# A change to a kernel

A Trainium2 kernel in raw Bass. Each change is traced through the code before it is run; then its result is given, and at the end why.

## The inputs

From the reference program:

~~~python
kernel_name = 'mk_hybrid_d1_jaxref_r8_e87bd2'
~~~

The reference program's inputs, by name, type and shape:

~~~text
L0_attn_a_hidden_state: float32 [1, 1024, 512]
L0_attn_a_wq: float32 [512, 512]
L0_attn_a_bq: float32 [512]
L0_attn_a_wk: float32 [512, 128]
L0_attn_a_bk: float32 [128]
L0_attn_a_wv: float32 [512, 128]
L0_attn_a_bv: float32 [128]
L0_attn_a_wo: float32 [512, 512]
L0_attn_a_bo: float32 [512]
L0_attn_b_scales_q: float32 [4, 4096]
L0_attn_b_scales_k: float32 [4, 1024]
L0_attn_b_scales_v: float32 [4, 1024]
L0_attn_b_scales_o: float32 [32, 512]
L0_attn_b_qw_q: int32 [512, 4096]
L0_attn_b_qw_k: int32 [512, 1024]
L0_attn_b_qw_v: int32 [512, 1024]
L0_attn_b_qw_o: int32 [4096, 512]
L0_ffn_W_base: float32 [512, 512]
L0_ffn_b_base: float32 [512]
L0_ffn_W_router: float32 [8, 512]
L0_ffn_A: float32 [8, 16, 512]
L0_ffn_B: float32 [8, 512, 16]
~~~

## The kernel

This version passes the check below. Parts that the changes do not touch are left out, as marked.

~~~python
from contextlib import ExitStack
import numpy as np
import concourse.bass as bass
from concourse import mybir
P = 128
S = 1024
D = 512
T = S // P
KC = D // P
HALF = S // 2
NH = 32
G = 8
R = NH // G
HD = D // NH
K_PART = (0, 0, 1, 0, 1, 2)
Q_PART = (0, 1, 0, 2, 1, 0)
STACK = HD * len(K_PART)
NEG = 3
KT = S // P
MM = R * (HALF // P) * 2
# ... lines 21 to 24 left out
RING = 3
ITEMS = MM + 3
def max_at(k):
    return k + (k >= 4) + (k >= 12) + (k >= 16)
MAX_OF = {max_at(k): k for k in range(MM)}
# ... lines 30 to 33 left out
NE = 8
# ... lines 35 to 56 left out
def build(nc, x_d, wq_d, bq_d, wk_d, bk_d, wv_d, bv_d, wo_d, bo_d,
# ... lines 58 to 62 left out
    with ExitStack() as ctx:
        def sb(name, shape, dt=F32):
            return ctx.enter_context(nc.sbuf_tensor(name, shape, dt))
        def sem(name):
            return ctx.enter_context(nc.semaphore(name))
# ... lines 68 to 70 left out
        identb = sb("identb", [P, P], BF16)
# ... lines 72 to 82 left out
        def ffn_weights(block):
            parts, at = [], 0
            for n in (KC * D, KC * (NE + ER), D, D):
                parts.append(block[:, at:at + n])
                at += n
            wbT_, raT_ = (w.rearrange("p (k n) -> p k n", k=KC) for w in parts[0:2])
            return wbT_, raT_, parts[2], parts[3]
        wbT, raT, bT, bb = ffn_weights(fw[:])
        wrT, aT = raT[:, :, 0:NE], raT[:, :, NE:]
        def scoped(mem, name, shape, dt=F32):
            return mem.enter_context(nc.sbuf_tensor(name, shape, dt))
        with ExitStack() as mem:
            xT = scoped(mem, "xT", [P, KC, S])
            proj = scoped(mem, "proj", [P, 4 * S])
            wq = proj[:, 0:KC * D].rearrange("p (k n) -> p k n", k=KC)
            wkv = proj[:, KC * D:KC * (D + 2 * P)].rearrange("p (k n) -> p k n", k=KC)
            q32 = proj[:, 3 * S:4 * S]
            pbuf = proj[:].rearrange("p (b n) -> p b n", b=4)
            pieces = scoped(mem, "pieces", [P, 4 * S])
            r32 = pieces[:, 0:S]
            parts = pieces[:, S:4 * S].bitcast(BF16).rearrange("p (b c n) -> p b c n", b=2, c=3)
            oall = pieces[:].rearrange("p (t n) -> p t n", t=T)
            qs = scoped(mem, "qs", [P, NH, S], BF16)
            ks = scoped(mem, "ks", [P, G, S], BF16)
            vx = scoped(mem, "vx", [P, KT, G, VW])
            vcur = scoped(mem, "vcur", [P, KT, VW])
            osb = scoped(mem, "osb", [P, HALF])
            mx = scoped(mem, "mx", [P, 2, MM // 2, 2])
            nm = scoped(mem, "nm", [P, 2, MM // 2])
            mparts = scoped(mem, "mparts", [P, MM // 2, 4], BF16)
# ... lines 113 to 117 left out
        wo = xT[:, 0:2, :].rearrange("p a (b n) -> p (a b) n", b=2)
        raw = xT[:, 2:4, :].rearrange("p a (b n) -> p (a b) n", b=2)
        with ExitStack() as mem:
            xTh, xTl = (scoped(mem, f"xT{c}", [P, KC, S], F16) for c in "hl")
# ... lines 122 to 126 left out
            nmb = scoped(mem, "nmb", [P, R])
            den = scoped(mem, "den", [P, R])
            rden = scoped(mem, "rden", [P, R])
            scoped(mem, "gap", [P, P])
            wh, wl = (scoped(mem, f"w{c}", [P, 2, KC, BW], F16) for c in "hl")
            woh, wol = (scoped(mem, f"wo{c}", [P, 2, R, D], F16) for c in "hl")
            st = scoped(mem, "st", [P, STAGES, BW])
            scale = scoped(mem, "scale", [P, 2, BW])
            cos = scoped(mem, "cosines", [P, T, HALF_D])
            sin = scoped(mem, "sines", [P, T, HALF_D])
            mask = scoped(mem, "mask", [P, P], BF16)
            ftmp = scoped(mem, "ftmp", [P, 4 * D + 16 * T + 8 * P + 4 * NE])
            hl = scoped(mem, "hl", [P, R, 2 * S], F16)
            hlT0 = scoped(mem, "hlT0", [P, R, 2 * (T - 1), P], F16)
            hlT1 = scoped(mem, "hlT1", [P, R, 2 * T, P], F16)
        hlT = (hlT0, hlT1)
# ... lines 143 to 148 stand in the diff
            return (at[:, 0:6 * T].rearrange("p (t n) -> p t n", n=6),
                    at[:, 6 * T:8 * T].rearrange("p (t n) -> p t n", n=2),
                    at[:, 8 * T:14 * T].rearrange("p (n t) -> p n t", t=T))
        def pairs(at):
            return at.rearrange("p (b j n) -> p b j n", b=2, j=2)
        norm_a = norm_views(tmp[:, 2 * D:2 * D + 14 * T])
        norm_b = norm_views(ftmp[:, 4 * D:4 * D + 14 * T])
        norms = (norm_a, norm_b, norm_b, norm_b)
        xh_a = [tmp[:, b * D:b * D + D] for b in range(2)]
        xh_b = [ftmp[:, b * D:b * D + D] for b in range(4)]
        xhs = (xh_a, xh_b, xh_b, xh_b)
        at = 4 * D + 16 * T
        hid, hidT = pairs(ftmp[:, at:at + 4 * P]), pairs(ftmp[:, at + 4 * P:at + 8 * P])
        pick = ftmp[:, at + 8 * P:at + 8 * P + 4 * NE].rearrange("p (j a n) -> p j a n", j=2, a=2)
        def turn_bank(phase, t):
            if phase == 2 and t >= T // 2:
# ... lines 165 to 173 left out
        ps = ctx.enter_context(nc.psum_tensor("ps", [P, 8, 512], F32))
        scratch = nc.dram_tensor("scratch", (5, 3, P, S), BF16, kind="Internal").ap()
# ... lines 176 to 189 left out
        s_wo = sem("s_wo")
        s_cst = sem("s_cst")
        s_raw = sem("s_raw")
        s_rawa = sem("s_rawa")
        s_idb = sem("s_idb")
        s_set = sem("s_set")
        s_bn = sem("s_stats")
        s_st = sem("s_var")
        s_sq = sem("s_sqrt")
        s_xh = sem("s_xh")
        s_lntr = sem("s_lntr")
        s_xt = sem("s_xt")
        s_qk = sem("s_qk")
        s_q32 = sem("s_q32")
        s_r1 = sem("s_r1")
        s_p2 = sem("s_p2")
# ... lines 206 to 211 stand in the diff
        s_we = sem("s_we")
        s_mm = sem("s_mm")
        s_mx = sem("s_mx")
        s_ch = sem("s_ch")
        s_rt = sem("s_rt")
        s_rw = sem("s_rw")
        s_sT = sem("s_sT")
        s_ex = sem("s_ex")
        s_vc = sem("s_vc")
        s_pv = sem("s_pv")
        s_ob = sem("s_ob")
        s_ot = sem("s_ot")
        s_on = sem("s_on")
        s_rec = sem("s_rec")
        s_wom = sem("s_wom")
        s_xa = sem("s_xa")
# ... lines 228 to 287 left out
        def _(sp):
            for t in range(T):
                sp.dma_start(xnat[:, t, :], x_nat[t]).then_inc(s_x[t], 16)
                if t == 0:
                    sp.dma_start(ident[:], ident_d).then_inc(s_cst, 16)
            sp.dma_start(wkv[:, :, 0:P], wk_d.rearrange("(k p) n -> p k n", p=P)).then_inc(s_wqkv, 16)
            sp.dma_start(bqk[:, 0:4], bq_d.rearrange("(j p) -> p j", p=P), allow_slow_non_contiguous=True).then_inc(s_wqkv, 16)
            sp.dma_start(bqk[:, 4:5], bk_d.rearrange("(j p) -> p j", p=P), allow_slow_non_contiguous=True).then_inc(s_wqkv, 16)
            sp.dma_start(wq, wq_d.rearrange("(k p) n -> p k n", p=P)).then_inc(s_wqkv, 16)
            sp.dma_start(wkv[:, :, P:], wv_d.rearrange("(k p) n -> p k n", p=P)).then_inc(s_wqkv, 16)
            sp.dma_start(bv[:], bv_d.partition_broadcast(P)).then_inc(s_wqkv, 16)
            for n, j in enumerate((4, 0, 1, 2, 3)):
                sp.wait_ge(s_p2, n + 1)
                sp.wait_ge(s_p3, n + 1)
                sp.dma_start(scratch[n].rearrange("c p n -> p c n"), parts[:, n % 2]).then_inc(s_scr[n], 16)
# ... lines 303 to 312 stand in the diff
                sp.dma_start(x[:, 2 * b:2 * b + 2, :], x_il[:, b]).then_inc(s_xr, 16)
            sp.dma_start(bo[:], bo_d.partition_broadcast(P)).then_inc(s_xr, 16)
            sp.dma_start(bb, bb_d.partition_broadcast(P)).then_inc(s_xr, 16)
            for r0, n, src, _ in SCALES:
                sp.dma_start(sn[r0:r0 + G, 0:n].rearrange("g (c n) -> g c n", c=KC), src).then_inc(s_sn, 16)
            sp.wait_ge(s_wt, KC)
            sp.dma_start(raw[:, 0, :], a_d.rearrange("e r d -> (e r) d")).then_inc(s_rawa, 16)
            sp.dma_start(raw[0:NE, 1, :], wr_d).then_inc(s_rawa, 16)
            for t in range(KC):
                sp.dma_start(raw[:, 2, t * ER:(t + 1) * ER].rearrange("p (e r) -> p e r", r=RANK),
                             b_d[:, t * P:(t + 1) * P, :].rearrange("e o r -> o e r")).then_inc(s_rawa, 16)
            for i, (r0, n, _, dst) in enumerate(SCALES):
                sp.wait_ge(s_snn, 2 * i + 2)
                sp.dma_start(dst, sn[r0:r0 + G, 0:n].rearrange("g (c n) -> g c n", c=KC)).then_inc(s_sns, 16)
                sp.dma_start(top_d[i:i + 1, :].rearrange("o g -> g o"), top[r0:r0 + G, 0:1],
# ... lines 328 to 349 left out
            def natural(b):
                sp.wait_ge(s_fx, 2 * b + 2)
                for n in (2 * b, 2 * b + 1):
                    for f in range(2):
                        sp.dma_start(xnat[f:P:2, n, :],
                                     x[HALF // 8 * (n % 2):HALF // 8 * (n % 2) + HALF // 8, 2 * b + f, :]
# ... lines 356 to 371 left out
                    sp.wait_ge(s_wlp, g2 * CHUNKS + c - STAGES + 1)
                    load_chunk(g2, c)
                for h in range(R):
                    sp.wait_ge(s_lo, u * R + h + 1)
                    if h == 0 and exists(*before(g, t, 2)):
                        sp.wait_ge(s_pvb, u - 1)
                    sp.dma_start_transpose(hlT[t % 2][:, h, 0:2 * (t + 1), :],
                                           hl[:, h, 0:2 * (t + 1) * P]).then_inc(s_tp[h], 16)
            steps(step)
            for t in range(T):
                sp.wait_ge(s_fx, T + t + 1)
                sp.dma_start(out_nat[t], xnat[:, t, :]).then_inc(s_out, 16)
            sp.wait_ge(s_out, 16 * T)
        @block.gpsimd
        def _(pool):
# ... lines 387 to 399 stand in the diff
            for t in range(T):
                pool.tensor_tensor(x[:, t, :], x[:, t, :], bo[:], ALU.add).then_inc(s_xb, 1)
            with pool.Fori(1, G) as g:
                pool.wait_ge(s_pv, g * (2 * KT))
                pool.tensor_copy(vcur[:], vx[:, :, ds(g, 1), :].rearrange("p t g w -> p t (g w)")).then_inc(s_vc, 1)
            def add_base_bias(buf, phase, bias):
                for t in range(T):
                    pool.wait_ge(s_xh, T * phase + t + 1)
                    pool.tensor_tensor(buf[:, t, :], buf[:, t, :], bias, ALU.add).then_inc(s_xb, 1)
            add_base_bias(x, 1, bb)
            def rope_add(v):
                pool.wait_ge(s_rope, v * 3 + 3)
                pool.tensor_tensor(rc1, rc1, rc2, ALU.add).then_inc(s_rpa, 1)
            def low_part(g, c, par):
                pool.wait_ge(s_wh, g * CHUNKS + c + 1)
                if c < KC:
                    pool.tensor_tensor(wl[:, par, c, :], st[:, c % STAGES, :], wh[:, par, c, :],
                                       ALU.subtract).then_inc(s_wlp, 1)
                else:
                    pool.tensor_tensor(wol[:, par, c - KC, :], st[:, c % STAGES, 0:D], woh[:, par, c - KC, :],
                                       ALU.subtract).then_inc(s_wlp, 1)
# ... lines 421 to 432 left out
        def _(act):
            def root(phase, half):
                nrm = norms[phase][2]
                c = slice(half * T // 2, (half + 1) * T // 2)
                act.wait_ge(s_st, 2 * phase + half + 1)
                nc.scalar.activation(nrm[:, 1, c], nrm[:, 0, c], ACT.Sqrt).then_inc(s_sq, 1)
            def tokens(phase, *tiles):
                for t in tiles:
                    c = slice(t * P, (t + 1) * P)
                    dst = (xT[:, :, c], xTw[:, :, c], xTh_il[:, :, t // 2, t % 2, :], xT[:, :, c])[phase]
                    act.wait_ge(s_lntr, T * phase + t + 1)
                    nc.scalar.activation(dst, ps[:, turn_bank(phase, t), :].rearrange("p (k n) -> p k n", k=KC),
                                         ACT.Copy, scale=XSCALE if phase == 2 else 1.0).then_inc(s_xt, 1)
            root(0, 0)
            tokens(0, 0, 1, 2, 3)
# ... lines 448 to 455 stand in the diff
                nc.scalar.activation(q32.rearrange("p (b n) -> p b n", b=2), ps[:, b:b + 2, :], ACT.Identity,
# ... lines 457 to 464 stand in the diff
                act.wait_ge(s_rt, n + 1)
                nc.scalar.activation(
                    qs[STACK:STACK + NEG, ds(g * R + 2 * r, 2), f * HALF:(f + 1) * HALF],
                    ps[STACK:STACK + NEG, bank, :].bitcast(BF16).rearrange("p (h n) -> p h n", h=2),
                    ACT.Copy).then_inc(s_rw, 1)
            def o_copy(u):
                act.wait_ge(s_pv, u * KT + KT)
                nc.scalar.activation(osb[:], ps[:, 3, :], ACT.Copy).then_inc(s_ob, 1)
            def exps(g, last, first=False):
                for f in range(2):
# ... lines 475 to 480 stand in the diff
                        nc.scalar.activation(pbuf[:, e % 4, :].rearrange("p (b n) -> p b n", b=2), ps[:, b:b + 2, :],
                                             ACT.Exp, scale=float(HD) ** -0.5).then_inc(s_ex, 1)
                        if e == 1 and not (first and f == 0):
                            o_copy(u - 1)
                        if e in (7, 9) and not (last and f == 1):
# ... lines 486 to 491 stand in the diff
            exps(G - 1, True)
            o_copy(2 * G - 1)
            def high_part(g, c, par):
                act.wait_ge(s_dq, g * CHUNKS + c + 1)
                if c < KC:
                    nc.scalar.activation(wh[:, par, c, :], st[:, c % STAGES, :], ACT.Copy).then_inc(s_wh, 1)
                else:
                    nc.scalar.activation(woh[:, par, c - KC, :], st[:, c % STAGES, 0:D], ACT.Copy).then_inc(s_wh, 1)
            def gate(q, p):
                act.wait_ge(s_fd, q * (T // 2) + p + 1)
                nc.scalar.activation(rts[:, 1, :], rts[:, 0, :], ACT.Exp).then_inc(s_fe, 1)
            def hidden_turned(q, p):
                act.wait_ge(s_ft, q * (T // 2) + p + 1)
                nc.scalar.activation(hidT[:, p % 2].rearrange("p j n -> p (j n)"), ps[:, 2 + p % 2, 0:2 * P],
                                     ACT.Copy).then_inc(s_fc, 1)
# ... lines 507 to 530 left out
            def values(v, par, t):
                act.wait_ge(s_rope, v * 3 + 3)
                nc.scalar.activation(vh[:, v_slot(t, par), :], ps[:, 7, P:2 * P], ACT.Copy,
                                     scale=HEADROOM / (XSCALE * WSCALE)).then_inc(s_vb, 1)
            def turned(v, t, par):
                act.wait_ge(s_qkT, v + 1)
                nc.scalar.activation(qTh[:, t % 2].rearrange("p h n -> p (h n)"), ps[:, 6, :], ACT.Copy,
                                     scale=HEADROOM / (XSCALE * WSCALE)).then_inc(s_qke, 1)
                c = k_slot(t, par) * P
                nc.scalar.activation(kTh[:, c:c + P], ps[:, 7, 0:P], ACT.Copy,
                                     scale=HEADROOM / (XSCALE * WSCALE)).then_inc(s_qke, 1)
            def context_high(g, t):
# ... lines 543 to 546 left out
                nc.scalar.activation(cTh[:].rearrange("p h n -> p (h n)"), ps[:, 5, :], ACT.Copy,
                                     scale=1.0 / PSCALE).then_inc(s_ch_b, 1)
            def step(g, t, par):
# ... lines 550 to 554 left out
                def exponentials(h):
                    if exists(*before(g, t, 1)) is False:
                        act.wait_ge(s_nat[h], 64)
                        act.wait_ge(s_xh, 2 * T + 2 * h + 2)
# ... lines 559 to 561 left out
                def high(h):
# ... lines 563 to 566 left out
                    nc.scalar.activation(hl[:, h, 0:n], pr[:, h, 0:n], ACT.Copy,
# ... lines 568 to 602 left out
        def _(dve):
# ... lines 604 to 611 left out
            def scales(phase, half):
                stats, mv, nrm = norms[phase]
                c = slice(half * T // 2, (half + 1) * T // 2)
# ... lines 615 to 625 left out
            def normal(phase, src, *tiles):
                mv, nrm = norms[phase][1:3]
                slots = xhs[phase]
                for t in tiles:
# ... lines 630 to 632 left out
                    nc.vector.tensor_scalar(slots[t % len(slots)], src[:, t, :], mv[:, t, 0:1], nrm[:, 5, t:t + 1],
                                            ALU.subtract, ALU.mult).then_inc(s_xh, 1)
            dve.wait_ge(s_cst, 16)
            nc.vector.tensor_copy(identb[:], ident[:]).then_inc(s_idb, 1)
            for half in range(2):
                tiles = range(half * T // 2, (half + 1) * T // 2)
                for t in tiles:
                    dve.wait_ge(s_x[t], 16)
                    statistics(0, xnat, t)
                scales(0, half)
                normal(0, xnat, *tiles)
            def q_parts(n):
                dve.wait_ge(s_q32, 2 * n + 2)
                if n >= 1:
                    dve.wait_ge(s_p2, n)
                    dve.wait_ge(s_p3, n)
                nc.vector.tensor_tensor(r32, q32, parts[:, n % 2, 0, :], ALU.subtract).then_inc(s_r1, 1)
                dve.wait_ge(s_r1, n + 1)
                dve.wait_ge(s_p2, n + 1)
# ... lines 652 to 667 stand in the diff
                    rows = slice(r0, r0 + G)
                    nc.vector.tensor_reduce(top[rows, 0:1], sn[rows, 0:n], AX.X, ALU.max,
                                            apply_absolute_value=True).then_inc(s_snn, 1)
                    dve.wait_ge(s_snn, 2 * i + 1)
                    link(nc.vector.tensor_scalar(top[rows, 0:1], top[rows, 0:1], 1e-30, None, ALU.max))
                    link(nc.vector.reciprocal(top[rows, 1:2], top[rows, 0:1]))
                    nc.vector.tensor_scalar(sn[rows, 0:n], sn[rows, 0:n], top[rows, 1:2], WSCALE,
                                            ALU.mult, ALU.mult).then_inc(s_snn, 1)
            def weight(n):
                dve.wait_ge(s_wt, n + 1)
                src = ps[:, 2 * (n % 2), :]
                if n < KC:
                    dst = wbT[:, n, :]
                elif n == KC:
                    dst, src = aT, src.rearrange("p (k n) -> p k n", k=KC)
                elif n == KC + 1:
                    dst = bT
                else:
                    dst, src = wrT, src[:, 0:KC * NE].rearrange("p (k n) -> p k n", k=KC)
                nc.vector.tensor_copy(dst, src).then_inc(s_we, 1)
            def maxima(u, f, k0, k1, bank):
                for k in range(k0, k1):
                    dve.wait_ge(s_mm, u * MM + k + 1)
                    nc.vector.tensor_reduce(mx[:, f, k // 2, k % 2:k % 2 + 1], ps[:, bank(k), :], AX.X,
                                            ALU.max).then_inc(s_mx, 1)
            def negate(u, f, first=False):
                dve.wait_ge(s_mx, u * MM + MM)
                if not first:
# ... lines 696 to 700 left out
                nc.vector.tensor_tensor(nm[:, 1, :], nm[:, 0, :], mparts[:, :, 0], ALU.subtract).then_inc(s_ch, 1)
# ... lines 702 to 704 left out
                nc.vector.tensor_tensor(mparts[:, :, 2], nm[:, 1, :], mparts[:, :, 1], ALU.subtract).then_inc(s_ch, 1)
            def normalise(g, f):
                u = g * 2 + f
                dve.wait_ge(s_ot, u + 1)
                o = ps[:, TURN_AT % RING, :].rearrange("p (t j w) -> p t j w", t=4, j=R)
                nc.vector.reciprocal(rc[:], o[:, :, :, HD]).then_inc(s_rec, 1)
                dve.wait_ge(s_rec, u + 1)
                nc.vector.tensor_tensor(
                    oall[:, 4 * f:4 * f + 4, ds(g * (R * HD), R * HD)].rearrange("p t (j d) -> p t j d", j=R),
                    o[:, :, :, 0:HD], rc[:].unsqueeze(3).broadcast_to([P, 4, R, HD]), ALU.mult).then_inc(s_on, 1)
            def in_ring(k):
                return max_at(k) % RING
            def group_a(g, last, first=False):
                for f in range(2):
                    u = g * 2 + f
                    if not (last and f == 1):
                        negate(u + 1, 1 - f)
                    if not last:
                        maxima(u + 2, f, 0, 4, in_ring)
                    elif f == 1:
                        weight(KC - 1)
                    if first and f == 1:
                        for n in range(5):
                            dve.wait_ge(s_scr[n], 16)
                    if f == 1:
                        normalise(g, 0)
                    elif not first:
                        normalise(g - 1, 1)
                    if not last:
                        maxima(u + 2, f, 4, MM, in_ring)
                    else:
                        if f == 0:
# ... lines 737 to 745 stand in the diff
            group_a(G - 1, True)
            normalise(G - 1, 1)
            def attended(*tiles):
                for i in tiles:
                    dve.wait_ge(s_wom, i + 1)
                    dve.wait_ge(s_xb, i + 1)
                    nc.vector.tensor_tensor(x[:, i, :], x[:, i, :], ps[:, BASE[i % 4], :], ALU.add).then_inc(s_xa, 1)
                    dve.wait_ge(s_xa, i + 1)
                    statistics(1, x, i)
            def route(q, p):
                i = q * (T // 2) + p
                logits, top8 = rt8[:, 0], rt8[:, 1]
                hidden = ps[:, 2 + p % 2, 0:2 * (NE + ER)].rearrange("p (j n) -> p j n", j=2)
                if i >= 1:
                    dve.wait_ge(s_hw, i)
# ... lines 761 to 765 left out
                nc.vector.tensor_tensor(rts[:, 0, :], top8[:, :, 1], top8[:, :, 0], ALU.subtract).then_inc(s_fd, 1)
# ... lines 767 to 804 left out
            def low_tokens(*tiles):
                for t in tiles:
                    dve.wait_ge(s_xt, 2 * T + t + 1)
                    nc.vector.scalar_tensor_tensor(xTl_il[:, :, t // 2, t % 2, :],
                                                   ps[:, turn_bank(2, t), :].rearrange("p (k n) -> p k n", k=KC), XSCALE,
                                                   xTh_il[:, :, t // 2, t % 2, :], ALU.mult, ALU.subtract).then_inc(s_xl, 1)
# ... lines 811 to 841 left out
            def values_low(v, par, t):
                dve.wait_ge(s_vb, v + 1)
                slot = v_slot(t, par)
                nc.vector.scalar_tensor_tensor(vl[:, slot, :], ps[:, 7, P:2 * P], HEADROOM / (XSCALE * WSCALE),
                                               vh[:, slot, :], ALU.mult, ALU.subtract).then_inc(s_vl, 1)
# ... lines 847 to 862 left out
            def maximum(u, h, n, par):
                dve.wait_ge(s_sc, u * R + h + 1)
                nc.vector.tensor_reduce(nmr[:, h:h + 1], flat(2 * (h % 2), n), AX.X, ALU.max, negate=True).then_inc(s_mxb, 1)
                dve.wait_ge(s_mxb, u * R + h + 1)
                nc.vector.tensor_scalar(nmb[:, h:h + 1], nmr[:, h:h + 1], factor[:, par, 0:1], None,
                                        ALU.mult).then_inc(s_nb, 1)
# ... lines 869 to 876 left out
            def low(u, h, n):
                dve.wait_ge(s_hi, u * R + h + 1)
                nc.vector.scalar_tensor_tensor(hl[:, h, n:2 * n], pr[:, h, 0:n], rden[:, h:h + 1], hl[:, h, 0:n],
                                               ALU.mult, ALU.subtract).then_inc(s_lo, 1)
            def turned(v, t, par):
                dve.wait_ge(s_qke, v * 2 + 2)
                nc.vector.scalar_tensor_tensor(qTl[:, t % 2].rearrange("p h n -> p (h n)"), ps[:, 6, :],
                                               HEADROOM / (XSCALE * WSCALE), qTh[:, t % 2].rearrange("p h n -> p (h n)"),
                                               ALU.mult, ALU.subtract).then_inc(s_ql, 1)
                c = slice(k_slot(t, par) * P, (k_slot(t, par) + 1) * P)
                nc.vector.scalar_tensor_tensor(kTl[:, c], ps[:, 7, 0:P], HEADROOM / (XSCALE * WSCALE), kTh[:, c],
                                               ALU.mult, ALU.subtract).then_inc(s_ql, 1)
# ... lines 889 to 895 left out
            def context_low(g, t):
                u = g * T + t
                dve.wait_ge(s_ch_b, u + 1)
                nc.vector.scalar_tensor_tensor(cTl[:].rearrange("p h n -> p (h n)"), ps[:, 5, :], 1.0 / PSCALE,
                                               cTh[:].rearrange("p h n -> p (h n)"),
                                               ALU.mult, ALU.subtract).then_inc(s_cx, 1)
            def step(g, t, par):
# ... lines 903 to 912 left out
                maximum(u, 0, n, par)
# ... lines 914 to 920 left out
                maximum(u, 1, n, par)
# ... lines 922 to 924 left out
                maximum(u, 2, n, par)
                low(u, 0, n)
                maximum(u, 3, n, par)
# ... lines 928 to 979 left out
        def _(pe):
            mm = nc.tensor.matmul
            def tokens(phase, *tiles):
                slots = xhs[phase]
                for t in tiles:
                    i = T * phase + t
                    pe.wait_ge(s_xh, i + 1)
                    if i >= 2:
                        pe.wait_ge(s_xt, i - 1)
                    if phase == 2 and t in (4, 5):
                        pe.wait_ge(s_fx, t + 3)
                    elif phase == 2 and t >= 2:
                        pe.wait_ge(s_xl, t - 1)
                    elif phase == 3 and t in (4, 5):
                        pe.wait_ge(s_eb, G * T * R)
                    for k in range(KC):
                        ins = nc.tensor.transpose(ps[:, turn_bank(phase, t), k * P:(k + 1) * P],
                                                  slots[t % len(slots)][:, k * P:(k + 1) * P], ident[:])
                    ins.then_inc(s_lntr, 1)
            pe.wait_ge(s_cst, 16)
# ... lines 1000 to 1021 stand in the diff
                    pe.wait_ge(s_rw, 4 * G)
                if n >= 2:
                    pe.wait_ge(s_we, n - 1)
                if n == KC:
                    pe.wait_ge(s_rawa, 16 * (2 + KC))
                for k in range(KC):
                    if n < KC:
                        src, dst = raw[:, k, n * P:(n + 1) * P], ps[:, 2 * (n % 2), k * P:(k + 1) * P]
                    elif n == KC:
                        src, dst = raw[:, 0, k * P:(k + 1) * P], ps[:, 2 * (n % 2), k * P:(k + 1) * P]
                    elif n == KC + 1:
                        src, dst = raw[:, 2, k * P:(k + 1) * P], ps[:, 2 * (n % 2), k * P:(k + 1) * P]
                    else:
                        src, dst = raw[0:NE, 1, k * P:(k + 1) * P], ps[:, 2 * (n % 2), k * NE:(k + 1) * NE]
                    ins = nc.tensor.transpose(dst, src, ident[0:src.shape[0], 0:src.shape[0]])
                ins.then_inc(s_wt, 1)
            def maximum(g, f, k, bank):
                h, qt, kh = k // 8, k // 2 % 4, k % 2
                mm(ps[:, bank, :], qs[0:STACK, ds(g * R + h, 1), f * HALF + qt * P:f * HALF + (qt + 1) * P],
                   ks[0:STACK, ds(g, 1), kh * HALF:(kh + 1) * HALF], start=True, stop=True).then_inc(s_mm, 1)
            def bank_free(u, at):
                at -= RING
                if at < 0:
                    at, u = {0: MM + 1, 1: MM + 2, 2: MM}[at + RING], u - 1
                if at == TURN_AT:
                    pe.wait_ge(s_on, u)
                elif at in ROWS_AT:
                    pe.wait_ge(s_rw, u * 2 + 3 + ROWS_AT.index(at))
                else:
                    pe.wait_ge(s_mx, (u + 2) * MM + MAX_OF[at] + 1)
            def maxima(g, f, k0, k1):
                for k in range(k0, k1):
                    bank_free(g * 2 + f - 2, max_at(k))
                    maximum(g, f, k, max_at(k) % RING)
            def rows(g, f, r, bank):
# ... lines 1057 to 1059 left out
                for i in range(8):
                    ins = nc.tensor.transpose(ps[STACK:STACK + NEG, bank, :].bitcast(BF16)[:, i * P:(i + 1) * P],
                                              mparts[:, 8 * r + i, 0:NEG], identb[:])
                ins.then_inc(s_rt, 1)
            def scores(g, f, kt, r, first=False):
# ... lines 1065 to 1067 left out
                if not (first and kt == 0):
                    pe.wait_ge(s_ex, u * (2 * KT) + 2 * kt + r - 1)
                for j in range(2):
                    ins = mm(ps[:, 4 + 2 * r + j, :], ks[0:STACK + NEG, ds(g, 1), kt * P:(kt + 1) * P],
                             qs[0:STACK + NEG, ds(g * R + 2 * r + j, 1), f * HALF:(f + 1) * HALF],
                             start=True, stop=True)
                ins.then_inc(s_sT, 1)
            def context(g, f, kt):
# ... lines 1076 to 1082 left out
                for j in range(R):
                    ins = mm(ps[VW * j:VW * j + VW, 3, :], vcur[:, kt, :],
                             pbuf[:, 2 * (kt % 2) + j // 2, (j % 2) * HALF:(j % 2 + 1) * HALF],
                             start=(kt == 0), stop=(kt == KT - 1))
                ins.then_inc(s_pv, 1)
            def turn(u):
                pe.wait_ge(s_ob, u + 1)
                for i in range(4):
                    ins = nc.tensor.transpose(ps[:, TURN_AT % RING, i * P:(i + 1) * P], osb[:, i * P:(i + 1) * P], ident[:])
                ins.then_inc(s_ot, 1)
            def group_a(g, last, first=False):
                for f in range(2):
                    u = g * 2 + f
                    end = last and f == 1
                    for kt in range(KT):
                        if kt == 1 and not (first and f == 0):
                            if not last:
                                bank_free(u, TURN_AT)
                            elif f == 0:
                                pe.wait_ge(s_mx, 2 * G * MM)
# ... lines 1103 to 1105 left out
                        if kt in (3, 4) and not end:
# ... lines 1107 to 1110 left out
                            rows(g + f, 1 - f, kt - 3, ROWS_AT[kt - 3] % RING)
                        for r in range(2):
                            if not last:
                                maxima(g + 1, f, 4 * kt + r, 4 * kt + r + 1)
                            if kt < KT - 1:
                                scores(g, f, kt + 1, r)
                            elif not end:
                                scores(g + f, 1 - f, 0, r)
                        if not last:
                            maxima(g + 1, f, 4 * kt + 2, 4 * kt + 3)
                        context(g, f, kt)
                        if not last:
                            maxima(g + 1, f, 4 * kt + 3, 4 * kt + 4)
                        elif f == 0 and kt >= 5:
                            weight(kt - 5)
                        elif f == 1 and kt == 0:
# ... lines 1127 to 1140 stand in the diff
                rows(0, 0, r, 2)
            for k in range(MM):
                pe.wait_ge(s_mx, MM + k - 2)
# ... lines 1144 to 1153 stand in the diff
            with pe.Fori(1, G - 1) as g:
                group_a(g, False)
            group_a(G - 1, True)
            pe.wait_ge(s_on, 2 * G - 1)
            turn(2 * G - 1)
            pe.wait_ge(s_on, 2 * G)
            pe.wait_ge(s_we, KC + 3)
            pe.wait_ge(s_wo, 16)
            def attended(*tiles):
                for i in tiles:
                    b, f = i // 2, i % 2
                    if i >= 4:
                        pe.wait_ge(s_xa, i - 3)
                    for c in range(4):
                        ins = mm(ps[:, BASE[i % 4], :], oall[:, 4 * f + c, b * P:(b + 1) * P], wo[:, c, :],
                                 start=(c == 0), stop=(c == 3))
# ... lines 1170 to 1176 left out
            def mixture(q, weights, src, between):
                wb, ra, wbt, _ = weights
                def hidden(p):
                    if p >= 2:
                        pe.wait_ge(s_fc, q * (T // 2) + p - 1)
                    elif q == 1:
                        pe.wait_ge(s_eb, G * T * R)
                    for j in range(2):
                        t = 2 * p + j
                        pe.wait_ge(s_xt, T * (2 * q + 1) + t + 1)
                        for k in range(KC):
                            ins = mm(ps[:, 2 + p % 2, j * (NE + ER):(j + 1) * (NE + ER)], src[:, k, t * P:(t + 1) * P],
                                     ra[:, k, :], start=(k == 0), stop=(k == KC - 1))
                    ins.then_inc(s_fh, 1)
                def base(t):
                    if t >= 4:
                        pe.wait_ge(s_fx, T * q + t - 3)
                    elif q == 0:
                        pe.wait_ge(s_xa, t + 5)
                    elif t < 2:
# ... lines 1197 to 1199 left out
                    for k in range(KC):
                        mm(ps[:, BASE[t % 4], :], src[:, k, t * P:(t + 1) * P], wb[:, k, :], start=(k == 0), stop=False)
# ... lines 1202 to 1206 left out
                def low_rank(p):
                    pe.wait_ge(s_fc, q * (T // 2) + p + 1)
                    for j in range(2):
                        mm(ps[:, BASE[(2 * p + j) % 4], :], hidT[:, p % 2, j, :], wbt,
# ... lines 1211 to 1228 left out
            def products(out, left, right, start, stop):
                for i, ((lh, ll), (rh, rl)) in enumerate(zip(left, right)):
                    mm(out, lh, rh, start=(start and i == 0), stop=False)
                    mm(out, lh, rl, start=False, stop=False)
                    ins = mm(out, ll, rh, start=False, stop=(stop and i == len(left) - 1))
                return ins
            def project(v, t, half, par):
                c = slice(t * P, (t + 1) * P)
# ... lines 1237 to 1246 left out
            def turn_b(v):
                pe.wait_ge(s_rpa, v + 1)
                pe.wait_ge(s_vl, v + 1)
                for h in range(BH):
                    dst = ps[:, 6, h * P:(h + 1) * P] if h < R else ps[:, 7, 0:P]
                    ins = nc.tensor.transpose(dst, rc1[:, h * P:(h + 1) * P], ident[:])
# ... lines 1253 to 1270 left out
            def keys(g, t, h, par):
# ... lines 1272 to 1275 left out
                elif exists(*before(g, t, 1)):
                    pe.wait_ge(s_eb, u * R + h - 1)
                b = 2 * (h % 2)
                for c in range(0, n, 512):
# ... lines 1280 to 1284 left out
                    if diag:
                        d = 0 if par else w - P
                        ins = mm(ps[:, b + c // 512, d:d + P], identb[:], mask[:], start=False, stop=True)
                ins.then_inc(s_sc, 1)
            def values(g, t, par):
# ... lines 1290 to 1297 left out
                for k in range(t + 1):
# ... lines 1299 to 1301 left out
                    mm(out, vh[:, slot, :], hi, start=(k == 0), stop=False)
                    mm(out, vl[:, slot, :], hi, start=False, stop=False)
                    ins = mm(out, vh[:, slot, :], lo, start=False, stop=(k == t))
# ... lines 1305 to 1336 left out
            mixture(1, (wbT, raT, bT, bb), xT, False)
# ... lines 1338 to 1362 left out
~~~

## The check

Each version is built for the chip and then run in the instruction-level simulator with its race detector on. The run must end, and the outputs must be finite and agree with the reference within bounds. A version can fail by a data race, a semaphore race, a deadlock, NaN or inf, wrong values, a read of memory that it has not written, or a refusal by the build. The simulator fills memory that was never written with NaN and refuses most reads of bytes that still belong to an earlier tile.

## Change 1, to the kernel above

~~~diff
--- before.py
+++ after.py
@@ -143,6 +143,10 @@
         rc1, rc2 = tmp[:, 0:BH * P], tmp[:, BH * P:2 * BH * P]
         mask32 = hl[:, 0, 0:2 * P].bitcast(F32)
         pr = x[:].rearrange("p (h b) n -> p h (b n)", h=R)
+        sel = x[:, 0:2, :].rearrange("p a n -> p (a n)").bitcast(BF16)[:, 0:5 * 3 * STACK].rearrange(
+            "p (i c n) -> p i c n", i=5, c=3)
+        QK_BANK = (2, 4, 6, 4, 6)
+        SEL_BANK = (0, 2, 4, 4, 4)
         xTw = proj[:].rearrange("p (k n) -> p k n", k=KC)
         xTh_il, xTl_il = (w[:].rearrange("p k (b n f) -> p k b f n", n=P, f=2) for w in (xTh, xTl))
         def norm_views(at):
@@ -206,6 +210,9 @@
         s_p3 = sem("s_p3")
         s_stk = [sem(f"s_stk{j}") for j in range(5)]
         s_scr = [sem(f"s_scr{n}") for n in range(5)]
+        s_sel = sem("s_selected")
+        s_sva = sem("s_stacked_act")
+        s_svd = sem("s_stacked_dve")
         s_v = sem("s_v")
         s_vx = sem("s_vx")
         s_wt = sem("s_wt")
@@ -303,10 +310,12 @@
                 sp.wait_ge(s_scr[n], 16)
                 for b in range(len(K_PART)):
                     rows = slice(HD * b, HD * b + HD)
-                    dst, part = (ks[rows], K_PART[b]) if j == 4 else (qs[rows, 8 * j:8 * j + 8, :], Q_PART[b])
-                    sp.dma_start(dst, scratch[n, part].rearrange("(h d) n -> d h n", d=HD)).then_inc(s_stk[j], 16)
+                    h0 = {4: 1, 0: R}.get(j, 0)
+                    dst, part = (ks[rows, h0:], K_PART[b]) if j == 4 else (qs[rows, 8 * j + h0:8 * j + 8, :], Q_PART[b])
+                    sp.dma_start(dst, scratch[n, part, h0 * HD:].rearrange("(h d) n -> d h n", d=HD)).then_inc(s_stk[j], 16)
             sp.wait_ge(s_qk, 5)
             sp.wait_ge(s_v, 2)
+            sp.wait_ge(s_sel, 5)
             sp.dma_start(raw, wb_d.rearrange("(t p) d -> p t d", p=P)).then_inc(s_raw, 16)
             sp.dma_start(wo, wo_d.rearrange("(k p) n -> p k n", p=P)).then_inc(s_wo, 16)
             for b in range(T // 2):
@@ -387,13 +396,30 @@
             pool.iota(iota8i[:], pattern=[[1, NE]], base=0, channel_multiplier=0).then_inc(s_set, 1)
             pool.memset(vx[:], 0.0).then_inc(s_set, 1)
             pool.wait_ge(s_set, 2)
-            pool.memset(ks[STACK:STACK + NEG], 1.0).then_inc(s_set, 1)
-            pool.wait_ge(s_set, 3)
             pool.memset(vx[:, :, :, HD:HD + 1], 1.0).then_inc(s_set, 1)
             pool.tensor_copy(iota8[:], iota8i[:]).then_inc(s_set, 1)
+            pool.memset(sel, 0.0).then_inc(s_set, 1)
+            pool.wait_ge(s_set, 5)
+            pool.wait_ge(s_idb, 1)
+            for b in range(len(K_PART)):
+                rows = slice(HD * b, HD * b + HD)
+                pool.tensor_copy(sel[:, 0, K_PART[b], rows], identb[:, 0:HD]).then_inc(s_set, 1)
+                pool.tensor_copy(sel[:, 1:5, Q_PART[b], rows],
+                                 identb[:, 0:R * HD].rearrange("p (h d) -> p h d", h=R)).then_inc(s_set, 1)
+            pool.wait_ge(s_set, 5 + 2 * len(K_PART))
+            pool.wait_ge(s_xh, T)
+            pool.memset(ks[STACK:STACK + NEG], 1.0).then_inc(s_set, 1)
+            pool.wait_ge(s_set, 6 + 2 * len(K_PART))
             for n in range(5):
+                if n >= 2:
+                    pool.wait_ge(s_q32, 2 * n + 2)
+                    pool.wait_ge(s_p3, n)
+                    pool.tensor_tensor(r32, q32, parts[:, n % 2, 0, :], ALU.subtract).then_inc(s_r1, 1)
                 pool.wait_ge(s_r1, n + 1)
                 pool.tensor_copy(parts[:, n % 2, 1, :], r32).then_inc(s_p2, 1)
+                if n >= 2:
+                    pool.wait_ge(s_p2, n + 1)
+                    pool.tensor_tensor(parts[:, n % 2, 2, :], r32, parts[:, n % 2, 1, :], ALU.subtract).then_inc(s_p3, 1)
             pool.wait_ge(s_vx, 2)
             pool.tensor_copy(vcur[:], vx[:, :, 0, :]).then_inc(s_vc, 1)
             pool.wait_ge(s_xr, 16 * 6)
@@ -448,8 +474,8 @@
             root(0, 1)
             tokens(0, 4, 5, 6, 7)
             act.wait_ge(s_wqkv, 16 * 6)
-            for n, j in enumerate((4, 0, 1, 2, 3)):
-                b = 2 + 2 * (n % 2)
+            def q_high(n, j):
+                b = QK_BANK[n]
                 act.wait_ge(s_qk, n + 1)
                 if n >= 1:
                     act.wait_ge(s_r1, n)
@@ -457,8 +483,25 @@
                                      bias=bqk[:, j:j + 1]).then_inc(s_q32, 1)
                 if n >= 2:
                     act.wait_ge(s_scr[n - 2], 16)
+                if n == 2:
+                    act.wait_ge(s_sel, 1)
+                elif n == 3:
+                    act.wait_ge(s_sel, 5)
                 nc.scalar.activation(parts[:, n % 2, 0, :].rearrange("p (b n) -> p b n", b=2), ps[:, b:b + 2, :],
                                      ACT.Identity, bias=bqk[:, j:j + 1]).then_inc(s_q32, 1)
+            def stacked(i):
+                act.wait_ge(s_sel, i + 1)
+                dst = ks[0:STACK, 0, :] if i == 0 else qs[0:STACK, i - 1, :]
+                nc.scalar.activation(dst.rearrange("p (b n) -> p b n", b=2), ps[0:STACK, SEL_BANK[i]:SEL_BANK[i] + 2, :],
+                                     ACT.Copy).then_inc(s_sva, 1)
+            q_high(0, 4)
+            q_high(1, 0)
+            stacked(0)
+            stacked(1)
+            stacked(3)
+            stacked(4)
+            q_high(2, 1)
+            q_high(3, 2)
             def row_copy(v, r, bank):
                 g, f = v
                 n = (g * 2 + f) * 2 + r
@@ -475,6 +518,8 @@
                     u = g * 2 + f
                     for e in range(2 * KT):
                         act.wait_ge(s_sT, u * (2 * KT) + e + 1)
+                        if first and f == 0 and e == 3:
+                            act.wait_ge(s_r1, 5)
                         if not (first and f == 0 and e < 4):
                             act.wait_ge(s_pv, u * KT + e // 2 - 1)
                         b = 4 + 2 * (e % 2)
@@ -486,6 +531,7 @@
                             row_copy((g + f, 1 - f), (e - 7) // 2, ROWS_AT[(e - 7) // 2] % RING)
             for r in range(2):
                 row_copy((0, 0), r, 2)
+            q_high(4, 3)
             exps(0, False, True)
             with act.Fori(1, G - 1) as g:
                 exps(g, False)
@@ -652,16 +698,18 @@
                 nc.vector.tensor_tensor(parts[:, n % 2, 2, :], r32, parts[:, n % 2, 1, :], ALU.subtract).then_inc(s_p3, 1)
             q_parts(0)
             q_parts(1)
-            dve.wait_ge(s_set, 5)
-            for c in range(2):
+            dve.wait_ge(s_sel, 3)
+            nc.vector.tensor_copy(qs[0:STACK, 1, :].rearrange("p (b n) -> p b n", b=2),
+                                  ps[0:STACK, SEL_BANK[2]:SEL_BANK[2] + 2, :]).then_inc(s_svd, 1)
+            def values_in(c):
+                if c == 0:
+                    dve.wait_ge(s_set, 4)
                 dve.wait_ge(s_v, c + 1)
                 nc.vector.tensor_tensor(
                     vx[:, 4 * c:4 * c + 4, :, 0:HD],
-                    ps[:, 6 + c, :].rearrange("p (t g d) -> p t g d", t=4, g=G),
+                    ps[:, 4 + c, :].rearrange("p (t g d) -> p t g d", t=4, g=G),
                     bv[:].rearrange("p (t g d) -> p t g d", t=1, g=G).broadcast_to([P, 4, G, HD]),
                     ALU.add).then_inc(s_vx, 1)
-            for n in range(2, 5):
-                q_parts(n)
             def normalise_scales():
                 dve.wait_ge(s_sn, 16 * 4)
                 for i, (r0, n, _, _) in enumerate(SCALES):
@@ -737,9 +785,13 @@
                             normalise_scales()
                         for n in (range(KC - 1), range(KC, KC + 3))[f]:
                             weight(n)
-            maxima(0, 0, 0, MM, lambda k: k % 2)
+            maxima(0, 0, 0, MM, lambda k: k % RING)
             negate(0, 0, True)
-            maxima(1, 1, 0, MM, lambda k: k % RING)
+            maxima(1, 1, 0, 20, lambda k: k % RING)
+            values_in(0)
+            maxima(1, 1, 20, 28, lambda k: k % RING)
+            values_in(1)
+            maxima(1, 1, 28, MM, lambda k: k % RING)
             group_a(0, False, True)
             with dve.Fori(1, G - 1) as g:
                 group_a(g, False)
@@ -1000,22 +1052,51 @@
             tokens(0, *range(T))
             pe.wait_ge(s_wqkv, 16 * 6)
             pe.wait_ge(s_xt, T)
-            for n, j in enumerate((4, 0, 1, 2, 3)):
-                if n >= 2:
-                    pe.wait_ge(s_q32, 2 * n - 2)
+            def project_a(n, c, k):
+                if c == 0 and k == 0 and n == 3:
+                    pe.wait_ge(s_sva, 4)
+                if c == 0 and k == 0 and n == 4:
+                    pe.wait_ge(s_q32, 6)
+                lhs = wkv[:, k, 0:P] if n == 0 else wq[:, k, (n - 1) * P:n * P]
+                ins = mm(ps[:, QK_BANK[n] + c, :], lhs, xT[:, k, c * HALF:(c + 1) * HALF],
+                         start=(k == 0), stop=(k == KC - 1))
+                if c == 1 and k == KC - 1:
+                    ins.then_inc(s_qk, 1)
+            def values_a(t):
+                if t == 0:
+                    pe.wait_ge(s_q32, 8)
+                for k in range(KC):
+                    ins = mm(ps[:, 4 + t // 4, (t % 4) * P:(t % 4 + 1) * P], xT[:, k, t * P:(t + 1) * P],
+                             wkv[:, k, P:2 * P], start=(k == 0), stop=(k == KC - 1))
+                if t % 4 == 3:
+                    ins.then_inc(s_v, 1)
+            def select(i):
+                n = 0 if i == 0 else 1
+                if i <= 1:
+                    pe.wait_ge(s_p2, n + 1)
+                    pe.wait_ge(s_p3, n + 1)
+                if i == 0:
+                    pe.wait_ge(s_set, 5 + 2 * len(K_PART))
+                elif i == 1:
+                    pe.wait_ge(s_q32, 4)
+                elif i == 3:
+                    pe.wait_ge(s_svd, 1)
+                elif i == 4:
+                    pe.wait_ge(s_sva, 3)
+                for c in range(2):
+                    for part in range(3):
+                        ins = mm(ps[0:STACK, SEL_BANK[i] + c, :], sel[:, i, part, :],
+                                 parts[:, n, part, c * HALF:(c + 1) * HALF], start=(part == 0), stop=(part == 2))
+                ins.then_inc(s_sel, 1)
+            for n in range(2):
                 for c in range(2):
                     for k in range(KC):
-                        lhs = wkv[:, k, 0:P] if j == 4 else wq[:, k, j * P:(j + 1) * P]
-                        ins = mm(ps[:, 2 + 2 * (n % 2) + c, :], lhs, xT[:, k, c * HALF:(c + 1) * HALF],
-                                 start=(k == 0), stop=(k == KC - 1))
-                ins.then_inc(s_qk, 1)
-                if n == 1:
-                    for t in range(T):
-                        for k in range(KC):
-                            ins = mm(ps[:, 6 + t // 4, (t % 4) * P:(t % 4 + 1) * P], xT[:, k, t * P:(t + 1) * P],
-                                     wkv[:, k, P:2 * P], start=(k == 0), stop=(k == KC - 1))
-                        if t % 4 == 3:
-                            ins.then_inc(s_v, 1)
+                        project_a(n, c, k)
+            select(0)
+            for k in range(KC):
+                project_a(2, 0, k)
+            select(1)
+            select(2)
             def weight(n):
                 if n == 0:
                     pe.wait_ge(s_raw, 16)
@@ -1127,14 +1208,28 @@
                             weight(KC - 1)
                         elif f == 1 and 3 <= kt < 6:
                             weight(kt + KC - 3)
-            pe.wait_ge(s_idb, 1)
-            pe.wait_ge(s_stk[4], 16 * len(K_PART))
-            pe.wait_ge(s_stk[0], 16 * len(K_PART))
             for k in range(MM):
-                if k >= 2:
-                    pe.wait_ge(s_mx, k - 1)
-                maximum(0, 0, k, k % 2)
-            pe.wait_ge(s_q32, 10)
+                if k == 0:
+                    pe.wait_ge(s_sva, 2)
+                elif k == 8:
+                    pe.wait_ge(s_svd, 1)
+                elif k == 16:
+                    pe.wait_ge(s_sva, 3)
+                elif k == 24:
+                    pe.wait_ge(s_sva, 4)
+                if k >= RING:
+                    pe.wait_ge(s_mx, k - RING + 1)
+                maximum(0, 0, k, k % RING)
+                if k == 3:
+                    select(3)
+                elif k == 7:
+                    select(4)
+                if k % 2 and k < 8:
+                    project_a(2, 1, k // 2)
+                elif k % 2 and k < 24:
+                    project_a(3, (k - 8) // 8, k // 2 % 4)
+                elif k % 2:
+                    project_a(4, 0, k // 2 % 4)
             for r in range(2):
                 if r == 1:
                     pe.wait_ge(s_rw, 1)
@@ -1144,10 +1239,17 @@
                 if k == 2:
                     pe.wait_ge(s_rw, 2)
                 maximum(0, 1, k, k % RING)
-            pe.wait_ge(s_set, 5)
+                if k % 2 and k < 8:
+                    project_a(4, 1, k // 2)
+                elif k % 2 and k < 24:
+                    values_a(k // 2 - 4)
+            pe.wait_ge(s_q32, 10)
+            pe.wait_ge(s_set, 6 + 2 * len(K_PART))
             pe.wait_ge(s_vx, 2)
             for r in range(2):
                 scores(0, 0, 0, r, True)
+            pe.wait_ge(s_stk[4], 16 * len(K_PART))
+            pe.wait_ge(s_stk[0], 16 * len(K_PART))
             group_a(0, False, True)
             for j in range(1, 4):
                 pe.wait_ge(s_stk[j], 16 * len(K_PART))
~~~

### Trace

1. The diff, hunk by hunk.
   - Views: `sel` (bf16, 5·3·STACK columns in `x[:, 0:2, :]`), `QK_BANK`, `SEL_BANK`.
   - Semaphores: `s_sel`, `s_sva`, `s_svd`.
   - SP: the stack DMAs skip ks head 0 and qs heads 0..3; `wait_ge(s_sel, 5)` is added.
   - Pool: `sel` is built, the `ks` ones memset moves after `s_xh >= T`, and Pool takes over the residuals for n >= 2.
   - ACT: `q_high` and `stacked` are added; `q_high(4, 3)` follows the row copies; exps gains a wait on `s_r1 >= 5`.
   - DVE: it copies selection 2, and `values_in` moves inside the maxima, reading banks 4 and 5.
   - PE: projections, selections and values are interleaved with maxima; ring depth is 3; the stk waits follow the first scores.

2. Shapes. STACK = 16·6 = 96, so `sel` takes 5·3·96 = 1440 bf16. Two x rows hold 1024 fp32 = 2048 bf16, so it fits. Block b copies `identb[:, 0:16]` to `sel[:, 0, K_PART[b], 16b:16b+16]`; the matmul out[m] = sum over p of sel[p,m]·part[p] picks rows 0..15 for ks head 0. For i = 1..4, `identb[:, 0:64]` viewed as (h d) gives head i-1 rows. The destination `sel[:, 1:5, part, rows]` is [P,4,16] and matches. Each of the six blocks uses one part, `K_PART[b]` or `Q_PART[b]`, and zeros fill the rest. The three bf16 parts give exactly one nonzero product per output, so the value is exact.

3. Pool counts in `s_set`. iota 1, memset vx 2, wait 2; vx ones 3, iota8 4, sel 5, wait 5; twelve copies reach 17 = 5+2·6; the ks memset makes 18 = 6+12. DVE waits 4 before vx: the fourth increment follows the vx ones, and other engines do not increment in the printed lines. Could increment 5 arrive before 3 and 4? Pool completes its queue FIFO, and 4 is met only with four done. The old code likewise waited 5 with no wait between the last two increments, though there 5 was the full count. Here, wait 4 can be met by {3,4} or by {3,5} only if Pool instructions complete out of order; the Trainium skill calls the GpSimd queue strict FIFO. The same single-engine increments stay in order, so this closes.

4. Does the ks memset overlap anything? ks rows 96..98 are disjoint from ACT's `ks[0:STACK, 0, :]` and from the DMAs. The new wait `s_xh >= T` suggests storage earlier in the layout is shared: `xTh` and other names in the later scope overlay these tensors, or `ks` overlaps the norm views. `ftmp` is used for norms phases 1 to 3 only. The wait is additional and cannot remove an order. x holds `sel`; `sp.dma_start(x[:, 2 * b:...])` reloads it after `s_sel >= 5`, when every selection has read it. `pr` also lies in x but is used much later. The x DMA has `s_sel` 5 from PE, which observed `s_set` 17, so the writes are ordered too.

5. Bank use on PE. QK(0) uses banks 2,3; QK(1) uses 4,5; select(0) uses 0,1. Turn banks of phase 0 are not printed; `s_xt >= T` precedes all of this. project_a(2,0) goes to bank 6, with 7 to follow. select(1) uses banks 2,3 after `s_q32 >= 4`, which covers both q_high(0) reads. select(2) uses 4,5: q_high(1) read 4,5 through `s_q32` 4. select(3) uses 4,5 after `s_svd >= 1`; select(4) uses 4,5 after `s_sva >= 3`. Maximum k=0 writes bank 0 after `s_sva >= 2`, covering stacked(0) (banks 0,1) and stacked(1) (banks 2,3). Ring banks 0..2 are free.

6. Projection 3 uses 4,5. It starts at k=9 after `s_sva >= 4`, so stacked(4) has read 4,5. Bank 5 begins at k=17. `project_a(2,1)` at k=1,3,5,7 takes kc 0..3 and increments `s_qk` to 3. `project_a(3, (k-8)//8, k//2%4)`: k=9 gives c 0, kc 0; k=15 gives kc 3; k=17 gives c 1, kc 0; k=23 gives c 1, kc 3, `s_qk` 4. `project_a(4,0)` at k=25..31 has kc 0..3 and waits `s_q32 >= 6`, so banks 6,7 have been read by q_high(2). Then in the f=1 loop k=1..7 supplies `project_a(4,1)`, `s_qk` 5.

7. ACT progress. q_high(2): `s_qk >= 3`, `s_r1 >= 2`, then q32 written (5), `s_scr[0]`, `s_sel >= 1`, then parts slot 0 (6). `s_sel >= 1` closes selection 0's read of parts slot 0. q_high(3): `s_qk >= 4`, `s_r1 >= 3` from Pool after `s_q32 >= 6` and `s_p3 >= 2`; `s_scr[1]`, `s_sel >= 5` closes slot 1. Values use banks 4,5 after `s_q32 >= 8`. q_high(4): row copies need rows(0,0), which need negate(0,0), thus all 32 maxima; project_a(4,0) needs only `s_q32` 6. Row copies need `s_rt` from the rows in PE after the loop. PE's k=25 wait needs q_high(2), which precedes row_copy in ACT. No cycle there.

8. PE f=1 loop: `values_a` at k=9..23 gives t = 0..7, t=0 waiting for `s_q32 >= 8`, satisfiable by q_high(3). DVE: maxima(1,1,0,20), values_in(0) needs `s_v` 1, issued at k=15 (t=3). PE at that point needs only earlier maxima, fine. values_in(1) after maximum 27 needs t=7 at k=23. PE then waits `s_q32 >= 10` from q_high(4), which needs `s_r1 >= 4`, `s_scr[2]`. SP's scratch loop: n=2 needs `s_p2`/`s_p3` 3, produced by Pool. Before that SP waits on `s_scr[n]` and issues stack DMAs; no wait on PE. Good.

9. Does the SP stack DMA for j=1 (heads 8..15) disturb maxima on heads 0..3? No. j=4 starts at head 1; j=0 covers heads 4..7. Scores(0,...) use ks head 0 and qs heads 0..3, so moving the stk waits later holds. However scores kt=0 read rows 96..98, set by the `s_set` 18 wait and row copies (`s_rw` 2 or more). group_a's maxima(g+1) use heads 4..7 and ks 1 after the stk waits.

10. `s_vx` and the vcur copy: Pool waits `s_vx >= 2` after its n=4 parts, then `s_vc`. DVE's `values_in` waits on Pool directly only through `s_set`; through `s_v` it needs Pool's n=2 residual, which comes before Pool's `s_vx` wait. The sum writes vx columns 0:HD, in bytes disjoint from the ones column. Scores into banks 4..7: bank 4,5 reads by values_in end at `s_vx` 2; banks 6,7 by `s_q32` 10.

11. pbuf aliases proj: slots 0..3 of 1024 columns. q32 is proj slot 3. exps e=3 writes slot 3 and now waits `s_r1 >= 5`, Pool's last q32 read. Slots 0..2 hold wq and wkv (2048 + 1024 columns): the weight reads end with project_a(4,1) and values_a, and `s_sT` carries PE order. oall aliases pieces, including r32 and parts: DVE waits all `s_scr` in group_a first f==1 before normalise. Pool's last r32 read has `s_p3` 5, awaited by SP before `s_scr[4]`. Closed.

12. Pool's residual: r32 at n=2 is written after `s_p3 >= 2`, so DVE's read of n=1 is over, and `s_p2 >= 2` is Pool's own n=1 copy. That copy read r32 and Pool's rewrite follows. Cores own fixed partitions, but a detector may want an order; `s_p3 >= 2` implies DVE waited `s_p2 >= 2`, transitively closing it. For n=3, `s_p3 >= 3` is Pool's own increment, itself after the wait `s_p2 >= 4-1`. Parts slot n%2 parts 1 and 2 are overwritten after scr[n-2], transitively through `s_q32 >= 2n+2`; selections are also covered by q_high's `s_sel` waits. `wait_ge(s_r1, n+1)` is self-satisfied.

13. Semaphore ownership: `s_r1`, `s_p3` increments change from DVE (1,2) to Pool (3..). Pool increments 3 only after `s_p3 >= 2`, which follows DVE's `s_r1` 2. Ordered. `s_p3` 3 likewise follows.

14. Does DVE's copy order deadlock? q_parts(1) then `s_sel >= 3`; select(2) needs `s_q32` 4 and p3 2: available. maxima(0,0) needs `s_mm`. PE at k=3 select(3) needs `s_svd`, already issued. select(4) at k=7 needs `s_sva >= 3`: ACT's stacked(3) waits `s_sel >= 4`. `s_sva` order: stacked(0)=1, (1)=2, (3)=3, (4)=4. Head 1 (k 8..15) waits `s_svd`, head 2 (16..) `s_sva` 3, head 3 `s_sva` 4, matching.

15. Ring handoff into rows and f=1. Rows(0,0,·,2) use bank 2; in the f=0 loop the last maximum on bank 2 is k=29, and mparts requires all maxima through negate (full `s_mx` 32). In the f=1 loop, `s_mx >= MM + k - 2`: at k=0 it asks 30, k=1 31, k=2 also `s_rw` 2. k=0 bank 0: last used by k=30, whose increment is the 31st; the rows had waited on `s_ch` after 32 (lines left out). PE issuing rows implies this. Closed.

16. Transposed matmul legality: bf16 operands with fp32 PSUM; ident transposes unchanged. Pool tensor ops touch SBUF only. Identb is ordered by `s_idb` for Pool; PE's removed `s_idb` wait is covered because `s_set` 17 follows Pool's `s_idb`. Storage under `x`: identb and x are separate. The dropped DVE `s_set` wait 5 also covered iota8; its first use lies in route, long after, and the ordering passes through PE's 18 and `s_vc`.

17. Forecast: no fault stands. The riskiest access is exps writing pbuf slot 3 over q32, closed by `act.wait_ge(s_r1, 5)`; next is the x reload over `sel`, closed by `sp.wait_ge(s_sel, 5)`. Remaining risk lies in left-out lines. The version is expected to pass.

Verdict before the run: it passes the check (chance of passing: 77 in 100).

### Result

The version passed the check. It also gave the right result on a Trainium2 chip.

## Why change 1 passed

A near version failed with a data race:

~~~text
RaceCondition: Serialization hazard (Pool instruction with Q7 core 6 writing SBUF partitions 96-111 then Pool instruction with Q7 core 0 writing SBUF partitions 96-111): the earlier instruction is Pool instruction #22 and engine Pool is only synchronized with Pool instructions through #10 when the current instruction issues; two Q7 cores both reading, or both writing, the same 16 SBUF partitions at the same time can corrupt data and hang the Pool engine (seen on trn2 hardware). Make the Pool engine wait for the earlier instruction's completion before it issues the current one.
Earlier instruction:
[cut]
~~~

From that version to this one:

~~~diff
--- before.py
+++ after.py
@@ -407,6 +407,8 @@
                 pool.tensor_copy(sel[:, 1:5, Q_PART[b], rows],
                                  identb[:, 0:R * HD].rearrange("p (h d) -> p h d", h=R)).then_inc(s_set, 1)
+            pool.wait_ge(s_set, 5 + 2 * len(K_PART))
             pool.wait_ge(s_xh, T)
             pool.memset(ks[STACK:STACK + NEG], 1.0).then_inc(s_set, 1)
+            pool.wait_ge(s_set, 6 + 2 * len(K_PART))
             for n in range(5):
                 if n >= 2:
@@ -499,6 +501,6 @@
             stacked(3)
             stacked(4)
-            for n, j in ((2, 1), (3, 2), (4, 3)):
-                q_high(n, j)
+            q_high(2, 1)
+            q_high(3, 2)
             def row_copy(v, r, bank):
                 g, f = v
@@ -530,4 +532,5 @@
             for r in range(2):
                 row_copy((0, 0), r, 2)
+            q_high(4, 3)
             exps(0, False, True)
             with act.Fori(1, G - 1) as g:
~~~

The easiest break is on Pool, where full-height writes meet `pool.memset(ks[STACK:STACK + NEG], 1.0)`. STACK is 96. The rule fits the message, which has core 0 writing partitions 96-111: Q7 cores are counted from the operand's start partition, and two cores may not both write the same 16 partitions at once. So core 0 serves this memset at partition 96, while core 6 writes 96-111 in the `sel` copies, which start at 0.

`pool.wait_ge(s_set, 5 + 2 * len(K_PART))`, value 17, makes all twelve copies complete before the memset issues. The near version lacked it: Pool was synchronized only through #10 and #22 was outstanding; twelve instructions past #10 fits the last of the twelve copies, which directly precede the memset. `pool.wait_ge(s_set, 6 + 2 * len(K_PART))`, value 18, guards the reverse order, before the full-height `parts` copies; removing it alone is not run.

The near version also put `q_high(4, 3)` before the row copies. It needs `s_qk` at 5, from `project_a(4, 1, ...)`, which PE issues after `pe.wait_ge(s_rw, 1)`; that increment comes from a row copy queued behind it on ACT. By the code this is a deadlock, but the race was reported first, so it is not run. Here the row copies come first.

The trace in hindsight. The outcome was right, but no step examined the Q7 hazard. Step 12 says "Cores own fixed partitions"; false: in the `ks` memset core 0 serves partition 96 onwards, which core 6 serves in full-height operands. Step 4 calls the memset rows disjoint from ACT and the DMAs, which holds, yet never compares the memset with its Pool neighbours. Step 3 counts 17 and 18 correctly without saying what those waits protect on Pool. Step 17 names q32 and `sel` reuse as riskiest; the near run shows the memset waits mattered. Step 7 places `q_high(4, 3)` after the row copies and finds no cycle, correctly, without citing the `s_rw` wait. Steps 4 (shared storage), 5 (turn banks) and 15 (the `s_ch` wait) leaned on left-out lines; the pass settles those doubts for the simulator, and the chip result was right.

To carry over. When a Pool instruction starting at a nonzero partition is moved next to full-height Pool instructions, recount the Q7 cores from each operand's start, and look for a completion wait on both sides wherever different cores touch the same 16 partitions.
